# A change to a kernel

A Trainium2 kernel in raw Bass. Each change is traced through the code before it is run; then its result is given, and at the end why.

## The inputs

From the reference program:

~~~python
kernel_name = 'mk_decoder_postln_d1_seqx_r8_bbb4d6'
~~~

The reference program's inputs, by name, type and shape:

~~~text
x: float32 [16, 128, 128]
ctx_1024: float32 [16, 128, 128]
L0_attn_ln_gamma: float32 [128]
L0_attn_ln_beta: float32 [128]
L0_attn_w_qkv: float32 [128, 3072]
L0_attn_w_out: float32 [1024, 128]
L0_attn_b_out: float32 [128]
L0_ffn_gate_w: float32 [128, 8]
L0_ffn_gate_b: float32 [8]
L0_ffn_w1: float32 [8, 128, 512]
L0_ffn_b1: float32 [8, 512]
L0_ffn_w2: float32 [8, 512, 128]
L0_ffn_b2: float32 [8, 128]
L0_ffn_ln_g: float32 [128]
L0_ffn_ln_b: float32 [128]
~~~

## The kernel

This version passes the check below. Parts that the changes do not touch are left out, as marked.

~~~python
import math
from contextlib import ExitStack
import concourse.bass as bass
from concourse import mybir
F32 = mybir.dt.float32
F32R = mybir.dt.float32r
U32 = mybir.dt.uint32
I32 = mybir.dt.int32
ALU = mybir.AluOpType
ACT = mybir.ActivationFunctionType
AX = mybir.AxisListType
B, N, D = 16, 128, 128
H, HD = 16, 64
PAIRS = H // 2
QUADS = H // 4
E, F = 8, 512
FT = F // 128
CHUNK = 512
EPS = 1e-5
INV_TEMP = 1.0 / 0.9
CROSS_SCALE = float(D) ** -0.5
CHUNKS = [0, 2 * CHUNK, CHUNK, 3 * CHUNK, 4 * CHUNK, 5 * CHUNK]
ROPE_CHUNKS = 4
COS, SIN = 0, 1
SLOTS = 128
GROUPS = [(0, 10), (10, B)]
ROUTED = [(0, 5), (5, 8), (8, 10), (10, 13), (13, B)]
GROUP_OF = [0, 0, 0, 1, 1]
LAST_PART = [2, 4]
TOKENS = [N * (n1 - n0) for n0, n1 in GROUPS]
TILES = [(2 * T - E) // SLOTS + E for T in TOKENS]
FIRST = [0, TILES[0]]
ALL_TILES = sum(TILES)
STRIDE = [2048, 1024]
ROWS = [E * S for S in STRIDE]
TAKEN = ALL_TILES * SLOTS
W = D + E
FULL = [T // SLOTS for T in TOKENS]
SCATTERED = [32 * (n1 - n0) for n0, n1 in ROUTED]
RING, LEAD = 8, 4
W_RING = 6
Y_RING = 6
WIDE = 2
SETS = [(n, n + WIDE) for n in range(0, B, WIDE)]
FIRST_SETS = GROUPS[0][1] // WIDE
Z_RING = 3
PAD = 8
def head_of(t, j):
    return 4 * (t // 2) + j, t % 2
def made(count, most):
    return min(count, most)
class Turn:
    def __init__(self, b):
        self.b = b
    def has(self, k):
        return 0 <= self.b + k < B
    def ring(self, k):
        return (self.b + k) % 2
def turns(iteration):
    for b in range(-3, B + 3):
        iteration(Turn(b))
def after(eng, sem, count):
    if count > 0:
        eng.wait_ge(sem, count)
def decoder_kernel(nc, x, ctx_kv, ln_gamma, ln_beta, w_qkv, w_out, b_out, gate_w, gate_b,
                   w1, b1, w2, b2, ffn_g, ffn_b, rope, masks, route, out):
    with ExitStack() as stack:
        def sb(name, shape, dt=F32):
            return stack.enter_context(nc.sbuf_tensor(name, shape, dt))
        def sem(name):
            return stack.enter_context(nc.semaphore(name))
        x_slots = [nc.dram_tensor(f"x_slots_{g}", (ROWS[g], W), F32, kind="Internal").ap() for g in range(2)]
        y_tokens = nc.dram_tensor("y_tokens", (TAKEN + 2 * B * N, D), F32, kind="Internal").ap()
        ps = stack.enter_context(nc.psum_tensor("ps", [128, 8, 512], F32))
        proj_ps = [ps[:, 0, :], ps[:, 1, :]]
        turn_ps = ps[:, 2, :]
        score_ps = [ps[:, 3, :], ps[:, 4, :]]
        probsT_ps = ps[:, 5, :]
        pv_ps = ps[:, 6, :]
# ... lines 80 to 88 left out
        earlier = sb("earlier", [128, 128])
# ... lines 90 to 93 left out
        fills = routes[0:1, 24:36]
        upto = routes[0:1, 36:100].rearrange("p (e o) -> p e o", e=E)
        tile_no = routes[0:1, 100:131]
        tile_row = routes[0:1, 131:162]
        token_row = routes[:, 162:162 + B]
        taken_row = routes[:, 162 + B:162 + B + ALL_TILES]
        ropes = sb("ropes", [128, 2, 2, HD])
        vec_rows = sb("vec_rows", [2 + E * FT, 128])
        vec_cols = sb("vec_cols", [128, 2 + E * FT])
        gamma, beta = vec_cols[:, 0:1], vec_cols[:, 1:2]
        bout_bc = sb("bout_bc", [128, D])
        gateb_bc = sb("gateb_bc", [128, E])
        ffng_bc = sb("ffng_bc", [128, D])
        ffnb_bc = sb("ffnb_bc", [128, D])
        gatew = sb("gatew", [128, E])
        b2_bc = sb("b2_bc", [128, E * D])
        half = sb("half", [128, 1])
        euler = sb("euler", [128, 1])
        hold = sb("hold", [128, 1])
        zeros = sb("zeros", [128, max(FULL) * W])
        wqkv_hi = sb("wqkv_hi", [128, 6, CHUNK], F32R)
        wqkv_lo = sb("wqkv_lo", [128, 6, CHUNK], F32R)
        wout = sb("wout", [128, PAIRS, D])
        w2_sb = sb("w2_sb", [128, E * FT * D])
        wqkv_in = [w2_sb[:, c * CHUNK:(c + 1) * CHUNK] for c in range(6)]
        x_all = sb("x_all", [128, B, W])
        ctx_in = sb("ctx_in", [128, 2, D])
        xc = sb("xc", [128, 2, D])
        xn_f = sb("xn_f", [128, 2, N])
        xn_hi = sb("xn_hi", [128, 2, N], F32R)
        xn_lo = sb("xn_lo", [128, 2, N], F32R)
        rope_cos = sb("rope_cos", [128, 2, CHUNK])
        rope_sin = sb("rope_sin", [128, 2, CHUNK])
        rot = sb("rot", [128, 2, CHUNK])
        rotT = sb("rotT", [128, 2, 2, PAIRS, N])
        v_sb = sb("v_sb", [128, 2, H * HD])
        probs = sb("probs", [128, QUADS, 4, N])
        negmax = sb("negmax", [128, QUADS, 4])
        den = sb("den", [128, QUADS, 4])
        rden = sb("rden", [128, QUADS, 4])
        probsT = sb("probsT", [128, 2, 4, N])
        headsT = sb("headsT", [128, 2, PAIRS, N])
        y1 = sb("y1", [128, D])
        x1 = sb("x1", [128, 2, D])
        x1ctxT = sb("x1ctxT", [128, 2, N])
        cdots = sb("cdots", [128, N])
        cprobs = sb("cprobs", [128, N])
        cprobsT = sb("cprobsT", [128, N])
        cneg = sb("cneg", [128, 2])
        cden = sb("cden", [128, 2])
        y2 = sb("y2", [128, D])
        x2T = sb("x2T", [128, 2, N])
        logits = sb("logits", [128, B, E])
        top = sb("top", [128, B, 8])
        top_at = sb("top_at", [128, B, 8], U32)
        pair_g = sb("pair_g", [128, 4, B])
        hot = sb("hot", [128, 2, B, E])
        sums = [sb(f"sums_{n}", [128, 2 * PAD, E]) for n in range(2)]
        carried = sb("carried", [128, E])
        row_e = sb("row_e", [128, 8, E])
        row_p = sb("row_p", [128, 2, 8, E])
        row_f = sb("row_f", [128, 2, 8])
        rows = sb("rows", [128, 2, B], U32)
        counts = sb("counts", [1, E])
        filled = sb("filled", [1, E, 12])
        tiles_of = sb("tiles_of", [1, E])
        ends_p = sb("ends_p", [1, E, E])
        ends = sb("ends", [1, E])
        past = sb("past", [1, 31, E])
# ... lines 163 to 178 left out
            def __init__(self, name, tiles=1):
                self.stats = sb(name + "_stats", [128, tiles, 6])
                self.mv = sb(name + "_mv", [128, tiles, 2])
                self.veps = sb(name + "_veps", [128, tiles])
                self.rstd = sb(name + "_rstd", [128, tiles])
                self.s_stats = sem(name + "_stats_made")
                self.s_mv = sem(name + "_moments_made")
                self.s_veps = sem(name + "_veps_made")
                self.s_rstd = sem(name + "_rstd_made")
                self.tiles_done = 0
            def moments(self, dve, tiles, at=0):
                k = len(tiles)
                self.tiles_done += k
                for t, tile in enumerate(tiles):
                    dve.bn_stats(self.stats[:, at + t, :], tile).then_inc(self.s_stats, 1)
                dve.wait_ge(self.s_stats, self.tiles_done)
                dve.memset(hold[:, :], 0.0)
                for t in range(k):
                    dve.bn_aggr(self.mv[:, at + t, :], self.stats[:, at + t, :]).then_inc(self.s_mv, 1)
                dve.wait_ge(self.s_mv, self.tiles_done)
                dve.tensor_scalar(self.veps[:, at:at + k], self.mv[:, at:at + k, 1], EPS, None,
                                  ALU.add).then_inc(self.s_veps, 1)
            def root(self, pool, n, k=1, at=0):
                pool.wait_ge(self.s_veps, n)
                pool.tensor_tensor(self.rstd[:, at:at + k], self.veps[:, at:at + k], half[:, :].to_broadcast([128, k]),
                                   ALU.pow).then_inc(self.s_rstd, 1)
        norm_x, norm_1, norm_2 = Norm("norm_x"), Norm("norm_1"), Norm("norm_2")
        norm_f, norm_3 = Norm("norm_f", Z_RING * WIDE), Norm("norm_3", Z_RING * WIDE)
        s_x = [sem("x_first_loaded"), sem("x_rest_loaded")]
        s_first = sem("ident_and_vectors_loaded")
        s_rope = sem("rope_tables_loaded")
        s_bout = sem("b_out_loaded")
        s_const = sem("other_consts_loaded")
        s_wqkv = [sem(f"wqkv_chunk_{c}_loaded") for c in range(6)]
        s_ctx = [sem("ctx_even_loaded"), sem("ctx_odd_loaded")]
        s_w2 = sem("w2_loaded")
        s_cleared = [sem("x_slots_0_cleared"), sem("x_slots_1_cleared")]
        s_turned = sem("three_transposed")
        s_x2T = sem("x2_transposed")
        s_proj = sem("proj_made")
        s_rotT = sem("rot_transposed")
        s_scores = sem("scores_made")
        s_probsT = sem("probs_transposed")
        s_pv = sem("pv_made")
        s_attn = sem("attn_out_made")
        s_dots = sem("cross_dots_made")
        s_cprobsT = sem("cross_probs_transposed")
        s_cross = sem("cross_out_made")
        s_vecT = sem("vec_transposed")
        s_vec = sem("vec_cols_made")
        s_half = sem("half_set")
        s_zeros = sem("zeros_set")
        s_wqkv_lo = [sem("wqkv_lo_made_by_VectorE"), sem("wqkv_lo_made_by_GpSimd")]
        s_xc = sem("xc_made")
        s_roped = sem("rope_products_made")
        s_negmax = sem("negmax_made")
        s_rden = sem("rden_made")
        s_heads = sem("heads_copied")
        s_y1 = sem("y1_made")
        s_x1 = sem("x1_made")
        s_cdots = sem("cross_dots_masked")
        s_cmax = sem("cross_max_made")
        s_cneg = sem("cross_negmax_made")
        s_crden = sem("cross_rden_made")
        s_y2 = sem("y2_made")
        s_x2 = sem("x2_made")
        s_wqkv_hi = sem("wqkv_hi_made")
        s_xn = sem("xn_made")
        s_rotT_sb = sem("rotT_copied")
        s_v = sem("v_copied")
        s_exp = sem("exp_made")
        s_probsT_sb = sem("probsT_copied")
        s_x1ctxT_sb = sem("x1ctxT_copied")
        s_cexp = sem("cross_exp_made")
        s_cprobsT_sb = sem("cross_probsT_copied")
        s_x2T_sb = sem("x2T_copied")
        s_rot = sem("rot_made")
        s_probs = sem("probs_normalised")
        s_biased = sem("x_biased")
        s_xn_lo = sem("xn_lo_made")
        s_logits = sem("logits_made")
        s_logits_sb = sem("logits_copied")
        s_top = sem("largest_found")
        s_where = sem("largest_experts_found")
        s_diff = sem("logit_difference_made")
        s_gexp = sem("gate_exp_made")
# ... lines 265 to 292 left out
        def bcast(v):
            return v.rearrange("(a n) -> a n", a=1).to_broadcast([128, v.shape[0]])
        def group_of(u):
            g = 0 if u < TILES[0] else 1
            return g, u - FIRST[g]
        @block.sync
        def _(sp):
# ... lines 300 to 314 left out
            def clear(g, lo, per):
                dst = x_slots[g][lo:lo + 128 * per].rearrange("(p r) d -> p (r d)", p=128)
                sp.dma_start(dst, zeros[:, 0:per * W]).then_inc(s_cleared[g], 16)
            def clear_group(g, experts):
                for e in experts:
                    clear(g, e * STRIDE[g], FULL[g])
            def iteration(t):
                b = t.b
                if b == -1:
                    sp.wait_ge(s_zeros, 1)
                    clear_group(0, range(0, 4))
                if b == 0:
                    clear_group(0, range(4, E))
                    clear(0, ROWS[0] - SLOTS, 1)
                if b == 1:
                    clear_group(1, range(E))
                    clear(1, ROWS[1] - SLOTS, 1)
                if b == 2:
                    sp.wait_ge(s_wqkv_lo[0], len(VECTOR_LOWS))
                    sp.wait_ge(s_wqkv_lo[1], len(POOL_LOWS))
                    sp.dma_start(w2_sb[:, :].rearrange("p (k d) -> p k d", d=D),
                                 w2.rearrange("e (f p) d -> p (e f) d", p=128)).then_inc(s_w2, 16)
                if t.has(-1):
                    r = t.ring(-1)
                    after(sp, s_cross, b - 2)
                    sp.dma_start(ctx_in[:, r, :], ctx_kv[b - 1]).then_inc(s_ctx[r], 16)
            turns(iteration)
            def load(u):
                g, t = group_of(u)
                n = u % RING
                row = sp.value_load(row_of[g][0:1, t:t + 1]).with_bounds(min_val=0, max_val=ROWS[g] - SLOTS)
                e = sp.value_load(expert_of[g][0:1, t:t + 1]).with_bounds(min_val=0, max_val=E - 1)
                after(sp, s_xt, u - RING + 1)
                after(sp, s_y, u - RING + 1)
                sp.dma_start(x_in[:, n, :], x_slots[g][bass.ds(row, SLOTS), :]).then_inc(s_x_in[n], 16)
                after(sp, s_h, 2 * (u - W_RING) + 2)
                sp.dma_start(w1_in[:, u % W_RING, :], w1.rearrange("e d f -> (e d) f")[bass.ds(e * D, D), :]
                             ).then_inc(s_w1_in[u % W_RING], 16)
            def scattered(tiles):
                for n in range(Y_RING):
                    sp.wait_ge(s_y_out[n], 16 * len(range(n, tiles, Y_RING)))
            def pair(k):
                n0, n1 = SETS[k]
                src = y_tokens[TAKEN + 2 * N * n0:TAKEN + 2 * N * n1].rearrange("(n p j) d -> p n (j d)", p=N, j=2)
                sp.dma_start(y_pair[:, n0:n1, :, :].rearrange("p n j d -> p n (j d)"), src).then_inc(s_paired[k], 16)
            def store(k):
                n0, n1 = SETS[k]
                if k < FIRST_SETS:
                    sp.wait_ge(s_res, k + 1)
                else:
                    sp.wait_ge(s_res_pool, k - FIRST_SETS + 1)
                sp.dma_start(out[n0:n1].rearrange("b p d -> p b d"), res[:, n0:n1, :]).then_inc(s_out, 16)
# ... lines 367 to 371 left out
            for u in range(LEAD, ALL_TILES):
# ... lines 373 to 379 left out
                if PAIRS_AFTER <= u < PAIRS_AFTER + FIRST_SETS:
                    pair(u - PAIRS_AFTER)
            for k in range(FIRST_SETS - 1):
                store(k)
            scattered(ALL_TILES)
            for k in range(FIRST_SETS, len(SETS)):
                pair(k)
            for k in range(FIRST_SETS - 1, len(SETS)):
                store(k)
            sp.wait_ge(s_out, 16 * len(SETS))
        @block.scalar
        def _(act):
# ... lines 392 to 395 left out
            def wqkv_high(c):
                act.wait_ge(s_wqkv[c], 16)
                act.activation(wqkv_hi[:, c, :], wqkv_in[c], ACT.Copy).then_inc(s_wqkv_hi, 1)
            wqkv_high(0)
            wqkv_high(1)
            act.wait_ge(s_vec, 1)
            def turned_copy(u):
                act.wait_ge(s_xt, u + 1)
                act.activation(xT[:, u % 3, :], xt_ps, ACT.Copy).then_inc(s_xt_sb, 1)
            def gelu(u, which, e):
                act.wait_ge(s_h, 2 * u + which + 1)
                for j in range(2):
                    f = 2 * which + j
                    ins = act.activation(g_sb[:, u % 2, f, :], h_ps[which][:, j * SLOTS:(j + 1) * SLOTS], ACT.Gelu,
                                         bias=vec_cols[:, bass.ds(e * FT + (2 + f), 1)])
                ins.then_inc(s_gelu, 1)
            def begin():
                turned_copy(0)
                turned_copy(1)
                act.wait_ge(s_tiles, 1)
                e = act.value_load(expert_of[0][0:1, 0:1]).with_bounds(min_val=0, max_val=E - 1)
                gelu(0, 0, e)
                gelu(0, 1, e)
            def tile(u):
                if u + 1 < ALL_TILES:
                    g, t = group_of(u + 1)
                    if u + 1 == FIRST[1]:
                        act.wait_ge(s_tiles, 2)
                    e = act.value_load(expert_of[g][0:1, t:t + 1]).with_bounds(min_val=0, max_val=E - 1)
                if u + 2 < ALL_TILES:
                    turned_copy(u + 2)
                if u + 1 < ALL_TILES:
                    gelu(u + 1, 0, e)
                    gelu(u + 1, 1, e)
            def drain(b, slot):
                if (b, slot) == BEGIN:
                    begin()
                for u in EARLY.get((b, slot), []):
                    tile(u)
            def exps(b, t):
                act.wait_ge(s_negmax, 4 * b + t + 1)
                after(act, s_probsT, 4 * (b - 1) + t + 1)
                for h in range(4):
                    e = act.activation(probs[:, t, h, :], score_ps[t % 2][:, h * N:(h + 1) * N], ACT.Exp,
                                       bias=negmax[:, t, h:h + 1], accum_out=den[:, t, h:h + 1])
                e.then_inc(s_exp, 1)
            def probsT_copy(b, t):
                act.wait_ge(s_probsT, 4 * b + t + 1)
                after(act, s_pv, 2 * b + t // 2)
                act.activation(probsT[:, t % 2, :, :].rearrange("p a b -> p (a b)"), probsT_ps,
                               ACT.Copy).then_inc(s_probsT_sb, 1)
            def rotT_copy(b, r, c):
                act.wait_ge(s_rotT, 4 * b + c + 1)
                act.activation(rotT[:, r, c % 2, 4 * (c // 2):4 * (c // 2) + 4, :],
                               turn_ps.rearrange("p (a b) -> p a b", a=4), ACT.Copy).then_inc(s_rotT_sb, 1)
            def iteration(t):
                b = t.b
                if t.has(-1):
                    probsT_copy(b - 1, 2)
                if t.has(0):
                    rotT_copy(b, t.ring(0), 2)
                    exps(b, 0)
                if t.has(-2) or t.has(2):
                    act.wait_ge(s_turned, b + 3)
                if t.has(-2):
                    act.activation(x1ctxT[:, :, :].rearrange("p a b -> p (a b)"), turn_ps[:, 0:2 * N],
                                   ACT.Copy).then_inc(s_x1ctxT_sb, 1)
                if t.has(2):
                    after(act, s_proj, 6 * (b + 1))
                    for xn in (xn_f, xn_hi):
                        act.activation(xn[:, t.ring(2), :], turn_ps[:, 2 * N:3 * N], ACT.Identity, bias=beta,
                                       scale=gamma).then_inc(s_xn, 1)
                drain(b, 0)
                if b == -2:
                    for c in range(2, 6):
                        wqkv_high(c)
                if t.has(-1):
                    probsT_copy(b - 1, 3)
                if t.has(0):
                    rotT_copy(b, t.ring(0), 3)
                    exps(b, 1)
                drain(b, 1)
                if t.has(0):
                    probsT_copy(b, 0)
                if t.has(1):
                    rotT_copy(b + 1, t.ring(1), 0)
                if t.has(0):
                    exps(b, 2)
                if t.has(-2):
                    act.wait_ge(s_cneg, b - 1)
                    act.activation(cprobs[:, :], cdots[:, :], ACT.Exp, bias=cneg[:, 1:2], scale=CROSS_SCALE,
                                   accum_out=cden[:, 0:1]).then_inc(s_cexp, 1)
                drain(b, 2)
                if t.has(-3):
                    act.wait_ge(s_x2T, b - 2)
                    act.activation(x2T[:, t.ring(-3), :], turn_ps[:, 0:N], ACT.Copy).then_inc(s_x2T_sb, 1)
                if t.has(0):
                    probsT_copy(b, 1)
                if t.has(1):
                    rotT_copy(b + 1, t.ring(1), 1)
                if t.has(0):
                    exps(b, 3)
                if t.has(-2):
                    act.wait_ge(s_cprobsT, b - 1)
                    act.activation(cprobsT[:, :], turn_ps[:, 0:N], ACT.Copy).then_inc(s_cprobsT_sb, 1)
                if t.has(1):
                    after(act, s_pv, 2 * b)
                    for j in range(2):
                        act.wait_ge(s_proj, 6 * (b + 1) + 5 + j)
                        act.activation(v_sb[:, t.ring(1), j * CHUNK:(j + 1) * CHUNK], proj_ps[j],
                                       ACT.Copy).then_inc(s_v, 1)
                drain(b, 3)
            turns(iteration)
            def gate_first(k):
                n0, n1 = SETS[k]
                act.wait_ge(s_gsteps[0 if k < FIRST_SETS else 1], 3)
                act.wait_ge(s_paired[k], 16)
                after(act, s_z, k - Z_RING + 1)
                for n in range(n0, n1):
                    ins = act.activation(z[:, k % Z_RING, n - n0, :], y_pair[:, n, 0, :], ACT.Copy,
                                         scale=pair_g[:, 2, n:n + 1])
                ins.then_inc(s_gated, 1)
            for u in range(EARLY_TILES, ALL_TILES):
                tile(u)
                for k in MIX_AT:
                    if u == MIX_AT[k]:
                        gate_first(k)
            for k in range(len(MIX_AT), len(SETS)):
                gate_first(k)
        @block.gpsimd
        def _(pool):
            pool.wait_ge(s_half, 1)
            def wqkv_low(c):
                pool.wait_ge(s_wqkv_hi, c + 1)
                pool.tensor_tensor(wqkv_lo[:, c, :], wqkv_in[c], wqkv_hi[:, c, :],
                                   ALU.subtract).then_inc(s_wqkv_lo[1], 1)
            def gate_exp(g):
                pool.wait_ge(s_diff, g + 1)
                n0, n1 = GROUPS[g]
                pool.tensor_tensor(pair_g[:, 1, n0:n1], euler[:, :].to_broadcast([128, n1 - n0]), pair_g[:, 0, n0:n1],
                                   ALU.pow).then_inc(s_gexp, 1)
            def scatter(c, n, j):
                g = GROUP_OF[c]
                pool.wait_ge(s_rows, c + 1)
                pool.wait_ge(s_cleared[g], CLEARED)
                pool.indirect_dma_start(out=x_slots[g], out_offset=bass.IndirectOffsetOnAxis(ap=rows[:, j, n:n + 1], axis=0),
                                        in_=x_all[:, n, :], in_offset=None).then_inc(s_scattered[c], 16)
            def rotate(b, c):
                pool.wait_ge(s_roped, 4 * b + c + 1)
                after(pool, s_rotT, 4 * b + c - 1)
                o = rot[:, c % 2, :].rearrange("p (h s j) -> p h s j", s=2, j=HD // 2)
                co = rope_cos[:, c % 2, :].rearrange("p (h s j) -> p h s j", s=2, j=HD // 2)
                si = rope_sin[:, c % 2, :].rearrange("p (h s j) -> p h s j", s=2, j=HD // 2)
                pool.tensor_tensor(o[:, :, 0, :], co[:, :, 0, :], si[:, :, 1, :], ALU.add)
                pool.tensor_tensor(o[:, :, 1, :], co[:, :, 1, :], si[:, :, 0, :], ALU.add).then_inc(s_rot, 1)
            def normalise(b, t):
                pool.wait_ge(s_rden, 4 * b + t + 1)
                pool.tensor_tensor(probs[:, t, :, :], probs[:, t, :, :],
                                   rden[:, t, :].unsqueeze(2).to_broadcast([128, 4, N]),
                                   ALU.mult).then_inc(s_probs, 1)
            def shift(c):
                n0, n1 = ROUTED[c]
                pool.wait_ge(s_scattered[c], SCATTERED[c])
                pool.tensor_tensor(x_all[:, n0:n1, 0:D], x_all[:, n0:n1, 0:D],
                                   ffnb_bc[:, :].unsqueeze(1).to_broadcast([128, n1 - n0, D]), ALU.add).then_inc(s_shifted, 1)
            def last_norm(k):
                n0, n1 = SETS[k]
                at = k % Z_RING * WIDE
                pool.wait_ge(norm_3.s_rstd, k + 1)
                for i in range(n1 - n0):
                    ins = pool.tensor_scalar(res[:, n0 + i, :], z2[:, k % Z_RING, i, :], norm_3.mv[:, at + i, 0:1],
                                             norm_3.rstd[:, at + i:at + i + 1], ALU.subtract, ALU.mult)
                ins.then_inc(s_res_pool, 1)
            def send(u):
                n = u % Y_RING
                pool.wait_ge(s_y, u + 1)
                pool.indirect_dma_start(out=y_tokens, out_offset=bass.IndirectOffsetOnAxis(ap=y_to[:, n, :], axis=0),
                                        in_=y_out[:, n, :], in_offset=None).then_inc(s_y_out[n], 16)
            def drain(b, slot):
                for c, n, j in SCATTER_AT.get((b, slot), []):
                    scatter(c, n, j)
                if (b, slot) == (B, 0):
                    for c in range(3):
                        shift(c)
                if (b, slot) == (B, 2):
                    gate_exp(0)
                for u in EARLY.get((b, slot), []):
                    send(u)
            def iteration(t):
                b = t.b
                if t.has(-1):
                    normalise(b - 1, 3)
                if t.has(-3):
                    norm_2.root(pool, b - 2)
                if t.has(1):
                    rotate(b + 1, 0)
                if t.has(0):
                    normalise(b, 0)
                drain(b, 0)
                if t.has(1):
                    rotate(b + 1, 1)
                if b == -1:
                    for c in POOL_LOWS[1:]:
                        wqkv_low(c)
                if t.has(2):
                    pool.wait_ge(s_xn, 2 * (b + 3))
                    pool.tensor_tensor(xn_lo[:, t.ring(2), :], xn_f[:, t.ring(2), :], xn_hi[:, t.ring(2), :],
                                       ALU.subtract).then_inc(s_xn_lo, 1)
                if t.has(0):
                    normalise(b, 1)
                drain(b, 1)
                if t.has(3):
                    norm_x.root(pool, b + 4)
                if b == -2:
                    wqkv_low(POOL_LOWS[0])
                if t.has(1):
                    rotate(b + 1, 2)
                if t.has(-1):
                    norm_1.root(pool, b)
                if t.has(0):
                    normalise(b, 2)
                drain(b, 2)
                if t.has(1):
                    rotate(b + 1, 3)
                if t.has(2):
                    if b == -2:
                        pool.wait_ge(s_bout, 16)
                    pool.wait_ge(s_xc, b + 3)
                    pool.tensor_tensor(x_all[:, b + 2, 0:D], x_all[:, b + 2, 0:D], bout_bc[:, :], ALU.add).then_inc(s_biased, 1)
                drain(b, 3)
# ... lines 626 to 652 left out
        def _(dve):
# ... lines 654 to 659 left out
            def rope_products(b, c):
                dve.wait_ge(s_proj, 6 * b + c + 1)
                after(dve, s_rot, 4 * b + c - 1)
                p = proj_ps[c % 2].rearrange("p (h j) -> p h j", j=HD)
                for kind, dst in ((COS, rope_cos), (SIN, rope_sin)):
                    table = ropes[:, c % 2, kind, :].unsqueeze(1).to_broadcast([128, CHUNK // HD, HD])
                    ins = dve.tensor_tensor(dst[:, c % 2, :].rearrange("p (h j) -> p h j", j=HD), p, table, ALU.mult)
                ins.then_inc(s_roped, 1)
            def row_max(b, t):
                dve.wait_ge(s_scores, 4 * b + t + 1)
                dve.tensor_reduce(negmax[:, t, :], score_ps[t % 2].rearrange("p (h k) -> p h k", h=4), AX.X,
                                  ALU.max, negate=True).then_inc(s_negmax, 1)
            def recip(b, t):
                dve.wait_ge(s_exp, 4 * b + t + 1)
                dve.reciprocal(rden[:, t, :], den[:, t, :]).then_inc(s_rden, 1)
            def heads_copy(b, r, o):
                dve.wait_ge(s_pv, 2 * b + o + 1)
                dve.tensor_copy(headsT[:, r, 4 * o:4 * o + 4, :].rearrange("p a b -> p (a b)"),
                                pv_ps).then_inc(s_heads, 1)
            def normed(norm, n, dst, src):
                dve.wait_ge(norm.s_rstd, n)
                return dve.tensor_scalar(dst, src, norm.mv[:, 0, 0:1], norm.rstd[:, 0:1], ALU.subtract, ALU.mult)
            def logits_copy(n):
                dve.wait_ge(s_logits, n + 1)
                dve.tensor_tensor(logits[:, n, :], logits_ps, gateb_bc[:, :], ALU.add).then_inc(s_logits_sb, 1)
            def find_largest(n):
                dve.wait_ge(s_logits_sb, n + 1)
                dve.max(top[:, n, :], logits[:, n, :]).then_inc(s_top, 1)
            def find_experts(n):
                dve.wait_ge(s_top, n + 1)
                dve.max_index(top_at[:, n, :], top[:, n, :], logits[:, n, :]).then_inc(s_where, 1)
            def mark_experts(c):
                n0, n1 = ROUTED[c]
                full = [128, 2, n1 - n0, E]
                dve.wait_ge(s_where, n1)
                dve.tensor_tensor(hot[:, :, n0:n1, :], iota8.unsqueeze(1).unsqueeze(1).to_broadcast(full),
                                  top_at[:, n0:n1, 0:2].rearrange("p n j -> p j n").unsqueeze(3).to_broadcast(full),
                                  ALU.is_equal).then_inc(s_choice[c], 1)
            def add_marks(c):
                n0, n1 = ROUTED[c]
                k = n1 - n0
                at, count, steps = SUMS[c]
                dve.wait_ge(s_choice[c], 1)
                dve.tensor_tensor(x_all[:, n0:n1, D:W], hot[:, 1, n0:n1, :],
                                  token_row[:, n0:n1].unsqueeze(2).to_broadcast([128, k, E]), ALU.add)
                if at > PAD:
                    dve.wait_ge(s_choice[c - 1], 2 + SUMS[c - 1][2])
                    dve.tensor_copy(sums[0][:, PAD, :], carried[:, :])
                dve.tensor_tensor(sums[0][:, at:at + k, :], hot[:, 0, n0:n1, :], hot[:, 1, n0:n1, :],
                                  ALU.add).then_inc(s_choice[c], 1)
            def sum_step(c, step):
                at, count, steps = SUMS[c]
                src, dst = sums[step % 2], sums[(step + 1) % 2]
                lo, hi, back = PAD, PAD + count, 1 << step
                dve.wait_ge(s_choice[c], 2 + step)
                ins = dve.tensor_tensor(dst[:, lo:hi, :], src[:, lo:hi, :], src[:, lo - back:hi - back, :], ALU.add)
                ins.then_inc(s_choice[c] if step < steps - 1 else s_summed, 1)
            def carry_sum(c):
                at, count, steps = SUMS[c]
                dve.wait_ge(s_summed, c + 1)
                dve.tensor_copy(carried[:, :], sums[steps % 2][:, PAD + count - 1, :]).then_inc(s_choice[c], 1)
            def take_ranks(c):
                n0, n1 = ROUTED[c]
                k = n1 - n0
                dve.wait_ge(s_rank, c + 1)
                if COUNTED[c]:
                    dve.tensor_copy(counts[:, :], count_ps[0:1, :]).then_inc(s_tsteps[GROUP_OF[c]], 1)
                dve.tensor_tensor(row_e[:, 0:k, :], rank_ps[:, 0:k * E].rearrange("p (n e) -> p n e", e=E),
                                  first_row[GROUP_OF[c]].unsqueeze(1).to_broadcast([128, k, E]), ALU.add).then_inc(s_rsteps[c], 1)
            def pick_rows(c):
                n0, n1 = ROUTED[c]
                k = n1 - n0
                dve.wait_ge(s_rsteps[c], 1)
                dve.tensor_tensor(row_p[:, :, 0:k, :], hot[:, :, n0:n1, :],
                                  row_e[:, 0:k, :].unsqueeze(1).to_broadcast([128, 2, k, E]), ALU.mult).then_inc(s_rsteps[c], 1)
            def make_rows(c):
                n0, n1 = ROUTED[c]
                dve.wait_ge(s_rsteps[c], 2)
                dve.tensor_reduce(row_f[:, :, 0:n1 - n0], row_p[:, :, 0:n1 - n0, :], AX.X, ALU.add).then_inc(s_rsteps[c], 1)
                dve.wait_ge(s_rsteps[c], 3)
                dve.tensor_copy(rows[:, :, n0:n1], row_f[:, :, 0:n1 - n0]).then_inc(s_rows, 1)
            def count_tiles(g):
                K = FULL[g]
                dve.wait_ge(s_tsteps[g], 1)
                dve.tensor_tensor(filled[:, :, 0:K], counts[:, :].unsqueeze(2).to_broadcast([1, E, K]),
                                  fills[:, 0:K].unsqueeze(1).to_broadcast([1, E, K]), ALU.is_gt).then_inc(s_tsteps[g], 1)
                dve.wait_ge(s_tsteps[g], 2)
                dve.tensor_reduce(tiles_of[:, :], filled[:, :, 0:K], AX.X, ALU.add).then_inc(s_tsteps[g], 1)
                dve.wait_ge(s_tsteps[g], 3)
                dve.tensor_tensor(ends_p[:, :, :], upto, tiles_of[:, :].unsqueeze(1).to_broadcast([1, E, E]),
                                  ALU.mult).then_inc(s_tsteps[g], 1)
                dve.wait_ge(s_tsteps[g], 4)
                dve.tensor_reduce(ends[:, :], ends_p[:, :, :], AX.X, ALU.add).then_inc(s_tsteps[g], 1)
            def place_tiles(g):
                T = TILES[g]
                dve.wait_ge(s_tsteps[g], 5)
                dve.tensor_tensor(past[:, 0:T, :], tile_no[:, 0:T].unsqueeze(2).to_broadcast([1, T, E]),
                                  ends[:, :].unsqueeze(1).to_broadcast([1, T, E]), ALU.is_ge).then_inc(s_tsteps[g], 1)
                dve.wait_ge(s_tsteps[g], 6)
                dve.tensor_reduce(tile_e[:, 0:T], past[:, 0:T, :], AX.X, ALU.add)
                dve.tensor_tensor(past_p[:, 0:T, :], past[:, 0:T, :], tiles_of[:, :].unsqueeze(1).to_broadcast([1, T, E]),
                                  ALU.mult).then_inc(s_tsteps[g], 1)
                dve.wait_ge(s_tsteps[g], 7)
                dve.tensor_reduce(tile_s[:, 0:T], past_p[:, 0:T, :], AX.X, ALU.add).then_inc(s_tsteps[g], 1)
                dve.tensor_scalar(expert_of[g][:, :], tile_e[:, 0:T], float(E - 1), None, ALU.min)
            def list_tiles(g):
                T = TILES[g]
                dve.wait_ge(s_tsteps[g], 8)
                dve.scalar_tensor_tensor(tile_r[:, 0:T], tile_s[:, 0:T], -float(SLOTS), tile_row[:, 0:T], ALU.mult,
                                         ALU.add).then_inc(s_tsteps[g], 1)
                dve.wait_ge(s_tsteps[g], 9)
                dve.scalar_tensor_tensor(tile_s[:, 0:T], tile_e[:, 0:T], float(STRIDE[g]), tile_r[:, 0:T], ALU.mult,
                                         ALU.add).then_inc(s_tsteps[g], 1)
                dve.wait_ge(s_tsteps[g], 10)
                dve.tensor_scalar(row_of[g][:, :], tile_s[:, 0:T], float(ROWS[g] - SLOTS), None, ALU.min).then_inc(s_tiles, 1)
            def gate_difference(g):
                n0, n1 = GROUPS[g]
                dve.wait_ge(s_top, n1)
                dve.tensor_tensor(pair_g[:, 0, n0:n1], top[:, n0:n1, 1], top[:, n0:n1, 0], ALU.subtract).then_inc(s_diff, 1)
            def gate_pair(g):
                n0, n1 = GROUPS[g]
                dve.wait_ge(s_gexp, g + 1)
                d, e, g0, g1 = (pair_g[:, j, n0:n1] for j in range(4))
                dve.tensor_scalar(d, e, 1.0, None, ALU.add).then_inc(s_gsteps[g], 1)
                dve.wait_ge(s_gsteps[g], 1)
                dve.reciprocal(g0, d).then_inc(s_gsteps[g], 1)
                dve.wait_ge(s_gsteps[g], 2)
                dve.tensor_tensor(g1, e, g0, ALU.mult).then_inc(s_gsteps[g], 1)
            def tile(u):
                g, t = group_of(u)
                n = u % Y_RING
                if t == 0:
                    dve.wait_ge(s_tiles, g + 1)
                e = dve.value_load(expert_of[g][0:1, t:t + 1]).with_bounds(min_val=0, max_val=E - 1)
                dve.wait_ge(s_oe, u + 1)
                after(dve, s_y_out[n], 16 * (u // Y_RING))
                dve.tensor_tensor(y_to[:, n, :], x_in[:, u % RING, bass.ds(e + D, 1)], taken_row[:, u:u + 1], ALU.max)
                dve.tensor_tensor(y_out[:, n, :], oe_ps[u % 2], b2_bc[:, bass.ds(e * D, D)], ALU.add).then_inc(s_y, 1)
# ... lines 798 to 827 left out
            def wqkv_low(c):
                dve.wait_ge(s_wqkv_hi, c + 1)
                dve.tensor_tensor(wqkv_lo[:, c, :], wqkv_in[c], wqkv_hi[:, c, :],
                                  ALU.subtract).then_inc(s_wqkv_lo[0], 1)
            def iteration(t):
# ... lines 833 to 861 left out
                if t.has(-2):
                    dve.wait_ge(s_dots, b - 1)
                    dve.tensor_tensor(cdots[:, :], small_ps, cmask[:, :], ALU.add).then_inc(s_cdots, 1)
                    dve.wait_ge(s_cdots, b - 1)
                    dve.tensor_reduce(cneg[:, 0:1], cdots[:, :], AX.X, ALU.max, negate=True).then_inc(s_cmax, 1)
                    dve.wait_ge(s_cmax, b - 1)
                    dve.tensor_scalar(cneg[:, 1:2], cneg[:, 0:1], CROSS_SCALE, None, ALU.mult).then_inc(s_cneg, 1)
# ... lines 869 to 877 left out
                if t.has(3):
                    dve.wait_ge(s_x[0 if b + 3 < 2 else 1], 16)
                    norm_x.moments(dve, [x_all[:, b + 3, 0:D]])
                if t.has(0):
# ... lines 882 to 915 left out
            def mix(k):
                n0, n1 = SETS[k]
                dve.wait_ge(s_gated, k + 1)
                for n in range(n0, n1):
                    cell = z[:, k % Z_RING, n - n0, :]
                    ins = dve.scalar_tensor_tensor(cell, y_pair[:, n, 1, :], pair_g[:, 3, n:n + 1], cell, ALU.mult, ALU.add)
                ins.then_inc(s_mixed, 1)
            def centre(k):
                at = k % Z_RING * WIDE
                dve.wait_ge(s_mixed, k + 1)
                norm_f.moments(dve, [z[:, k % Z_RING, i, :] for i in range(WIDE)], at)
                for i in range(WIDE):
                    ins = dve.scalar_tensor_tensor(z1[:, k % Z_RING, i, :], z[:, k % Z_RING, i, :],
                                                   norm_f.mv[:, at + i, 0:1], ffng_bc[:, :], ALU.subtract, ALU.mult)
                ins.then_inc(s_z, 1)
            def add_residual(k):
                n0, n1 = SETS[k]
                at = k % Z_RING * WIDE
                dve.wait_ge(norm_f.s_rstd, k + 1)
                dve.wait_ge(s_shifted, 3 if k < FIRST_SETS else len(ROUTED))
                dve.wait_ge(s_z, k + 1)
                if k - Z_RING >= FIRST_SETS:
# ... lines 938 to 944 left out
            def last_norm(k):
                n0, n1 = SETS[k]
                at = k % Z_RING * WIDE
                dve.wait_ge(norm_3.s_rstd, k + 1)
                for i in range(WIDE):
                    ins = dve.tensor_scalar(res[:, n0 + i, :], z2[:, k % Z_RING, i, :], norm_3.mv[:, at + i, 0:1],
                                            norm_3.rstd[:, at + i:at + i + 1], ALU.subtract, ALU.mult)
                ins.then_inc(s_res, 1)
# ... lines 953 to 997 left out
        def _(pe):
            pe.wait_ge(s_first, 16 * 4)
            pe.transpose(probsT_ps[:, 0:2 + E * FT], vec_rows[:, :], ident[0:2 + E * FT, 0:2 + E * FT]).then_inc(s_vecT, 1)
            def project(b, r, c):
                if c == 0:
                    pe.wait_ge(s_xn_lo, b + 1)
                if c < 2:
                    after(pe, s_v, 2 * b + c - 1)
                else:
                    pe.wait_ge(s_roped, 4 * b + c - 1)
                if b == 0:
                    engine = 0 if c in VECTOR_LOWS else 1
                    pe.wait_ge(s_wqkv_lo[engine], (VECTOR_LOWS, POOL_LOWS)[engine].index(c) + 1)
                pe.matmul(proj_ps[c % 2], xn_hi[:, r, :], wqkv_hi[:, c, :], start=True, stop=False)
                pe.matmul(proj_ps[c % 2], xn_hi[:, r, :], wqkv_lo[:, c, :], start=False, stop=False)
                pe.matmul(proj_ps[c % 2], xn_lo[:, r, :], wqkv_hi[:, c, :], start=False,
                          stop=True).then_inc(s_proj, 1)
            def turned_copied(b):
                after(pe, s_x1ctxT_sb, made(b - 1, B))
                after(pe, s_xn, made(2 * (b + 3), 2 * B))
            def transpose_rot(b, c):
                pe.wait_ge(s_rot, 4 * b + c + 1)
                after(pe, s_rotT_sb, 4 * b + c)
                if c == 0:
                    turned_copied(b - 1)
                if c == 1:
                    after(pe, s_x2T_sb, b - 3)
                if c == 2:
                    after(pe, s_cprobsT_sb, b - 2)
                if c == 3:
                    turned_copied(b)
                for p in range(4):
                    ins = pe.transpose(turn_ps[:, p * N:(p + 1) * N], rot[:, c % 2, p * 128:(p + 1) * 128], ident[:, :])
                ins.then_inc(s_rotT, 1)
            def turn_three(t):
                b = t.b
                after(pe, s_rotT_sb, made(4 * b + 3, 4 * B))
                after(pe, s_cprobsT_sb, made(b - 2, B))
                turned_copied(b - 1)
                if t.has(-2):
                    pe.wait_ge(s_x1, b - 1)
                    pe.wait_ge(s_ctx[t.ring(-2)], 16 * (b // 2))
                    pe.transpose(turn_ps[:, 0:N], x1[:, t.ring(-2), :], ident[:, :])
                    ins = pe.transpose(turn_ps[:, N:2 * N], ctx_in[:, t.ring(-2), :], ident[:, :])
                if t.has(2):
                    pe.wait_ge(s_xc, b + 3)
                    ins = pe.transpose(turn_ps[:, 2 * N:3 * N], xc[:, t.ring(2), :], ident[:, :])
                ins.then_inc(s_turned, 1)
            def scores(b, r, t):
                pe.wait_ge(s_rotT_sb, 4 * b + (2 if t < 2 else 4))
                after(pe, s_exp, 4 * b + t - 1)
                for j in range(4):
                    pair, side = head_of(t, j)
                    rows_ = slice(HD * side, HD * side + HD)
                    ins = pe.matmul(score_ps[t % 2][:, j * N:(j + 1) * N], rotT[rows_, r, 0, pair, :],
                                    rotT[rows_, r, 1, pair, :], start=True, stop=True)
                ins.then_inc(s_scores, 1)
            def transpose_probs(b, t):
                pe.wait_ge(s_probs, 4 * b + t + 1)
                after(pe, s_probsT_sb, 4 * b + t)
                for j in range(4):
                    ins = pe.transpose(probsT_ps[:, j * N:(j + 1) * N], probs[:, t, j, :], ident[:, :])
                ins.then_inc(s_probsT, 1)
            def values(b, r, o):
                pe.wait_ge(s_probsT_sb, 4 * b + 2 * o + 2)
                pe.wait_ge(s_v, 2 * b + 2)
                after(pe, s_heads, 2 * b + o)
                for j in range(8):
                    quad = 2 * o + j % 2
                    pair, side = head_of(quad, j // 2)
                    h = 2 * pair + side
                    ins = pe.matmul(pv_ps[HD * side:HD * side + HD, (j // 2) * N:(j // 2 + 1) * N],
                                    v_sb[:, r, h * HD:(h + 1) * HD], probsT[:, quad % 2, j // 2, :],
                                    start=True, stop=True)
                ins.then_inc(s_pv, 1)
            def router(n, r):
                pe.wait_ge(s_x2T_sb, n + 1)
                pe.wait_ge(s_y1, made(n + 3, B))
                pe.wait_ge(s_cdots, made(n + 2, B))
                if n + 3 in RANKED:
                    pe.wait_ge(s_rsteps[RANKED.index(n + 3)], 1)
                pe.matmul(logits_ps, x2T[:, r, :], gatew[:, :], start=True, stop=True).then_inc(s_logits, 1)
            def ranks(c):
                n0, n1 = ROUTED[c]
                k = n1 - n0
                at, count, steps = SUMS[c]
                summed = sums[steps % 2]
                pe.wait_ge(s_summed, c + 1)
                before = summed[:, at - 1:at - 1 + k, :].rearrange("p n e -> p (n e)")
                for j in range(2):
                    chosen = hot[:, j, n0:n1, :].rearrange("p n e -> p (n e)")
                    pe.matmul(rank_ps[:, 0:k * E], earlier[:, :], chosen, start=(j == 0), stop=False)
                ins = pe.matmul(rank_ps[:, 0:k * E], ones[:, :], before, start=False, stop=True)
                if COUNTED[c]:
                    ins = pe.matmul(count_ps, ones[:, :], summed[:, PAD + count - 1, :], start=True, stop=True)
                ins.then_inc(s_rank, 1)
            def turn_tile(u):
                n = u % RING
                pe.wait_ge(s_x_in[n], 16 * (u // RING + 1))
                after(pe, s_xt_sb, u)
                pe.transpose(xt_ps, x_in[:, n, 0:D], ident[:, :]).then_inc(s_xt, 1)
            def hidden(u, which):
                n = u % W_RING
                if which == 0:
                    pe.wait_ge(s_xt_sb, u + 1)
                    pe.wait_ge(s_w1_in[n], 16 * (u // W_RING + 1))
                after(pe, s_gelu, 2 * (u - 1) + which + 1)
                for j in range(2):
                    f = 2 * which + j
                    ins = pe.matmul(h_ps[which][:, j * SLOTS:(j + 1) * SLOTS], w1_in[:, n, f * 128:(f + 1) * 128],
                                    xT[:, u % 3, :], start=True, stop=True)
                ins.then_inc(s_h, 1)
            def expert_out(u, which, e):
                pe.wait_ge(s_gelu, 2 * u + which + 1)
                if which == 0:
                    after(pe, s_y, u - 1)
                    if u == 1:
                        pe.wait_ge(s_probsT_sb, 4 * B)
                for j in range(2):
                    f = 2 * which + j
                    ins = pe.matmul(oe_ps[u % 2], g_sb[:, u % 2, f, :], w2_sb[:, bass.ds(e * F + f * D, D)],
                                    start=(f == 0), stop=(f == FT - 1))
                if which == 1:
                    ins.then_inc(s_oe, 1)
            def begin():
                pe.wait_ge(s_v, 2 * B)
                pe.wait_ge(s_exp, 4 * B)
                pe.wait_ge(s_w2, 16)
                turn_tile(0)
                turn_tile(1)
                hidden(0, 0)
                hidden(0, 1)
# ... lines 1130 to 1142 left out
            def drain(b, slot):
                if (b, slot) == BEGIN:
                    pe.wait_ge(s_tiles, 1)
                    begin()
                for u in EARLY.get((b, slot), []):
                    tile(u)
            def iteration(t):
# ... lines 1150 to 1157 left out
                if t.has(-3):
                    pe.wait_ge(s_cprobsT_sb, b - 2)
                    after(pe, s_y1, made(b - 1, B))
                    after(pe, s_logits_sb, b - 3)
                    pe.matmul(small_ps, cprobsT[:, :], ctx_in[:, t.ring(-3), :], start=True, stop=True).then_inc(s_cross, 1)
                if t.has(1):
                    project(b + 1, t.ring(1), 0)
# ... lines 1165 to 1174 left out
                if t.has(-2):
                    pe.wait_ge(s_x1ctxT_sb, b - 1)
                    after(pe, s_y2, b - 2)
                    pe.matmul(small_ps, x1ctxT[:, 0, :], x1ctxT[:, 1, :], start=True, stop=True).then_inc(s_dots, 1)
                if t.has(1):
                    project(b + 1, t.ring(1), 2)
# ... lines 1181 to 1193 left out
                if t.has(-1):
# ... lines 1195 to 1198 left out
                    if b in RANKED[0:3]:
                        ranks(RANKED.index(b))
                    for p in range(PAIRS):
                        ins = pe.matmul(small_ps, headsT[:, t.ring(-1), p, :], wout[:, p, :], start=(p == 0),
                                        stop=(p == PAIRS - 1))
                    ins.then_inc(s_attn, 1)
                if b == RANKED[3]:
                    pe.wait_ge(s_cdots, B)
                    ranks(3)
                if t.has(-3):
                    pe.wait_ge(s_x2, b - 2)
                    after(pe, s_rotT_sb, made(4 * (b + 1) + 1, 4 * B))
                    turned_copied(b)
                    pe.transpose(turn_ps[:, 0:N], x_all[:, b - 3, 0:D], ident[:, :]).then_inc(s_x2T, 1)
                drain(b, 2)
                if t.has(0):
# ... lines 1215 to 1220 left out
                if t.has(-2):
                    pe.wait_ge(s_cexp, b - 1)
                    after(pe, s_rotT_sb, made(4 * (b + 1) + 2, 4 * B))
                    after(pe, s_x2T_sb, b - 2)
                    pe.transpose(turn_ps[:, 0:N], cprobs[:, :], ident[:, :]).then_inc(s_cprobsT, 1)
                if t.has(-3):
                    router(b - 3, t.ring(-3))
# ... lines 1228 to 1233 left out
VECTOR_LOWS, POOL_LOWS = [0, 2, 3], [1, 4, 5]
CONSTS = 16 * 9
CLEARED = 16 * (E + 1)
ROUTE_COLS = 162 + B + ALL_TILES
SUMS = [(PAD, 5, 3), (PAD + 1, 4, 2), (PAD + 1, 3, 2), (PAD, 3, 2), (PAD + 1, 4, 2)]
BEGIN = (B, 0)
EARLY = {(B, 1): [0], (B, 2): [1, 2], (B, 3): [3], (B + 1, 0): [4], (B + 1, 1): [5], (B + 1, 2): [6], (B + 1, 3): [7],
         (B + 2, 0): [8], (B + 2, 1): [9], (B + 2, 2): [10], (B + 2, 3): [11]}
EARLY_TILES = 12
LATE = 12
CHOSEN = [n1 + 3 for n0, n1 in ROUTED[0:4]]
RANKED = [first + 1 for first in CHOSEN]
SCATTER_AT = {(10, 0): [(0, 0, 0)], (10, 1): [(0, 0, 1)], (10, 2): [(0, 1, 0)], (10, 3): [(0, 1, 1)],
# ... lines 1247 to 1252 left out
COUNTED = [False, False, True, False, True]
SHIFT_AT = 27
PAIRS_AFTER = 37
MIX_AT = {0: 33, 1: 36, 2: 39, 3: 42}
_INS = ['x', 'ctx_1024', 'L0_attn_ln_gamma', 'L0_attn_ln_beta', 'L0_attn_w_qkv', 'L0_attn_w_out', 'L0_attn_b_out',
        'L0_ffn_gate_w', 'L0_ffn_gate_b', 'L0_ffn_w1', 'L0_ffn_b1', 'L0_ffn_w2', 'L0_ffn_b2', 'L0_ffn_ln_g',
        'L0_ffn_ln_b']
def shape_constants():
    import numpy as np
    inv = (1.0 / 10000.0 ** (np.arange(0, HD, 2, dtype=np.float32) / np.float32(HD))).astype(np.float32)
    angle = np.arange(N, dtype=np.float32)[:, None] * inv[None, :]
    sin, cos = np.sin(angle), np.cos(angle)
    table = np.stack([np.concatenate([cos, cos], 1), np.concatenate([sin, -sin], 1)], 1)
    rope = np.stack([table * np.float32(HD ** -0.5), table], 1).astype(np.float32)
    masks = np.zeros((3, 128, 128), np.float32)
    masks[0] = np.eye(128)
# ... lines 1269 to 1279 left out
def kernel(**inputs):
# ... lines 1281 to 1287 left out
    for name, a in given:
        arrays[f"in_{name}_dram"] = a
        args.append(nc.dram_tensor(f"in_{name}_dram", a.shape, _mybir.dt.from_np(a.dtype), kind="ExternalInput").ap())
    args.append(nc.dram_tensor("out_0_dram", (B, N, D), F32, kind="ExternalOutput").ap())
# ... lines 1292 to 1295 left out
~~~

## The check

Each version is built for the chip and then run in the instruction-level simulator with its race detector on. The run must end, and the outputs must be finite and agree with the reference within bounds. A version can fail by a data race, a semaphore race, a deadlock, NaN or inf, wrong values, a read of memory that it has not written, or a refusal by the build. The simulator fills memory that was never written with NaN and refuses most reads of bytes that still belong to an earlier tile.

## Change 1, to the kernel above

~~~diff
--- before.py
+++ after.py
@@ -125,7 +125,8 @@
         rope_cos = sb("rope_cos", [128, 2, CHUNK])
         rope_sin = sb("rope_sin", [128, 2, CHUNK])
         rot = sb("rot", [128, 2, CHUNK])
-        rotT = sb("rotT", [128, 2, 2, PAIRS, N])
+        qT = sb("qT", [128, 2, 2, PAIRS, N])
+        kT = sb("kT", [128, 2, PAIRS, N])
         v_sb = sb("v_sb", [128, 2, H * HD])
         probs = sb("probs", [128, QUADS, 4, N])
         negmax = sb("negmax", [128, QUADS, 4])
@@ -227,6 +228,7 @@
         s_vecT = sem("vec_transposed")
         s_vec = sem("vec_cols_made")
         s_half = sem("half_set")
+        s_blank = sem("other_heads_blanked")
         s_zeros = sem("zeros_set")
         s_wqkv_lo = [sem("wqkv_lo_made_by_VectorE"), sem("wqkv_lo_made_by_GpSimd")]
         s_xc = sem("xc_made")
@@ -446,8 +448,13 @@
                                ACT.Copy).then_inc(s_probsT_sb, 1)
             def rotT_copy(b, r, c):
                 act.wait_ge(s_rotT, 4 * b + c + 1)
-                act.activation(rotT[:, r, c % 2, 4 * (c // 2):4 * (c // 2) + 4, :],
-                               turn_ps.rearrange("p (a b) -> p a b", a=4), ACT.Copy).then_inc(s_rotT_sb, 1)
+                turned = turn_ps.rearrange("p (a b) -> p a b", a=4)
+                four = slice(4 * (c // 2), 4 * (c // 2) + 4)
+                if c % 2:
+                    act.activation(kT[:, r, four, :], turned, ACT.Copy).then_inc(s_rotT_sb, 1)
+                else:
+                    act.activation(qT[0:HD, r, 0, four, :], turned[0:HD], ACT.Copy)
+                    act.activation(qT[HD:128, r, 1, four, :], turned[HD:128], ACT.Copy).then_inc(s_rotT_sb, 1)
             def iteration(t):
                 b = t.b
                 if t.has(-1):
@@ -524,6 +531,9 @@
                 gate_first(k)
         @block.gpsimd
         def _(pool):
+            pool.memset(qT[HD:128, :, 0, :, :], 0.0)
+            pool.memset(qT[0:HD, :, 1, :, :], 0.0).then_inc(s_blank, 1)
+            pool.wait_ge(s_blank, 1)
             pool.wait_ge(s_half, 1)
             def wqkv_low(c):
                 pool.wait_ge(s_wqkv_hi, c + 1)
@@ -1046,11 +1056,12 @@
             def scores(b, r, t):
                 pe.wait_ge(s_rotT_sb, 4 * b + (2 if t < 2 else 4))
                 after(pe, s_exp, 4 * b + t - 1)
+                if b == 0 and t == 0:
+                    pe.wait_ge(s_blank, 1)
                 for j in range(4):
                     pair, side = head_of(t, j)
-                    rows_ = slice(HD * side, HD * side + HD)
-                    ins = pe.matmul(score_ps[t % 2][:, j * N:(j + 1) * N], rotT[rows_, r, 0, pair, :],
-                                    rotT[rows_, r, 1, pair, :], start=True, stop=True)
+                    ins = pe.matmul(score_ps[t % 2][:, j * N:(j + 1) * N], qT[:, r, side, pair, :], kT[:, r, pair, :],
+                                    start=True, stop=True)
                 ins.then_inc(s_scores, 1)
             def transpose_probs(b, t):
                 pe.wait_ge(s_probs, 4 * b + t + 1)
~~~

### Trace

1. The diff, hunk by hunk.
 - SBUF: `rotT` [128,2,2,8,128] goes; `qT` [128,2,2,8,128] and `kT` [128,2,8,128] come.
 - One new semaphore, `s_blank`.
 - ScalarE `rotT_copy`: odd chunks copy to `kT`. Even chunks use two half-partition copies to `qT`, the second incrementing `s_rotT_sb`.
 - GpSimd: two memsets of the other halves of `qT`, one increment, one own wait.
 - TensorE `scores`: a wait on `s_blank` at b=0, t=0. Operands span 128 partitions, and `side` is an index of `qT`.

2. Chunk meaning. `CHUNKS = [0, 2*CHUNK, CHUNK, 3*CHUNK, ...]` makes c=0,2 the q columns and c=1,3 the k columns. The old index `c % 2` put q at 0 and k at 1, and `scores` used 0 as stationary and 1 as moving. The new `kT` takes c=1 (pairs 0..3) and c=3 (pairs 4..7). `qT` takes c=0 and c=2 with the same `four`. The mapping is kept.

3. Does the 128-row product equal the 64-row one? For side 0, `qT[:, r, 0, pair]` holds q in rows 0..63 and zeros in 64..127. For side 1 it holds zeros in 0..63 and q in 64..127. `kT` holds both heads of the pair, all finite and written. The foreign half adds 0·k = 0. At t=0, j=0 `head_of` gives (0,0); at t=3, j=3 it gives (7,1), inside 8 pairs. The values are right.

4. Who writes each byte first? The memsets `qT[HD:128, :, 0, :, :]` and `qT[0:HD, :, 1, :, :]` cover both ring slots. The ScalarE copies write `qT[0:HD, r, 0]` and `qT[HD:128, r, 1]`, so the two writers never overlap. The blank halves are never rewritten, and one blanking serves all 16 batches.

5. Does one increment on the second memset also cover the first? The Trainium skill's GPSIMD page says each core starts the next instruction after finishing its share of the previous one, and that completion needs all eight cores. When the second memset is complete, every core has finished the first. `s_blank` therefore reaches 1 with both halves written. TensorE waits for it before its first score matmul and its later matmuls follow in program order. The memsets wait on nothing, so this cannot deadlock.

6. The two ScalarE copies share one increment on the second. ScalarE is strict FIFO, and `exps` already puts its increment on the last of four. Counts stay one per chunk: for b=0, t=0 needs `s_rotT_sb` ≥ 2 and t=2 needs ≥ 4; for b=15, t=3 needs 64. The four chunks per batch provide exactly these. `transpose_rot` and `turn_three` also see an increment only after both reads of `turn_ps`.

7. Reuse of a ring slot: chunks 0 and 1 of batch b+1 are copied in iteration b and chunks 2 and 3 in iteration b+1, into the slot of b-1. The copies of b+1 wait `s_rotT` from transposes that TensorE issues after the scores of b-1, and matmuls complete in program order. That chain is the same for `qT` and `kT`. Nothing is lost with the split.

8. Operands: ScalarE reads PSUM partitions 64..127 in fp32 and writes SBUF partitions 64..127, which is legal. GpSimd touches SBUF only. Stationary [128,128] and moving [128,128], fp32, give 128 columns per matmul; four of them fill 512 columns, one bank. All are legal. Each score matmul has `start=True`; clearing bits does not clear data, and nothing accumulates later.

9. Space: growth is 16384 + 8192 − 16384 = 8192 bytes per partition. The skill's SBUF page gives 224 − 16, about 208 KiB usable. Is the kernel near it? TOKENS are 1280 and 768, so TILES are 27 and 19, in all 46. Visible allocations of the old version:
 - `earlier` 512, `routes` about 896, `ropes` 1024, `vec_rows` 512, `vec_cols` 136, broadcasts and `gatew` 1600, `b2_bc` 4096, three small 12, `zeros` 5440: 14228.
 - `wqkv_hi` and `wqkv_lo` 24576, `wout` 4096, `w2_sb` 16384: 59284.
 - `x_all` 8704, `ctx_in` and `xc` 2048, three `xn` 3072, rope and `rot` 12288, `rotT` 16384: 101780.
 - `v_sb` 8192, `probs` 8192, small 192, `probsT` 4096, `headsT` 8192: 130644.
 - `y1` to `x2T` 5648, logits, top and gates 1792, `hot` and `sums` 2048, rows 992, counts to `past` 1728: 142852.

10. The remaining buffers, the norms apart, are allocated in omitted lines, but their shapes follow from use:
 - `past_p` and the tile lists about 1732, `x_in` 4352, `w1_in` 12288, `xT` 1536, `g_sb` 4096, `y_out` and `y_to` 3096: 169952.
 - `y_pair` 16384, `z`, `z1`, `z2` 9216, `res` 8192: 203744.
 - `ident`, `cmask`, `ones` 1536, norms about 600: about 205880.

 The old version fits with about 7000 bytes spare. The new one needs about 214070, about 1,200 above the limit of about 212,800.

11. Could an omitted line alias one of these and make room? For `z`, `z1` and `z2` the waits argue against it: `gate_first` waits only on `s_z` before rewriting `z`, while `z1` may still await `add_residual` and `z2` may await `last_norm`. For `res`, `y_pair` or `w1_in`, an alias over dead attention buffers cannot be excluded. The one printed alias, `wqkv_in` over `w2_sb`, saves 12288 bytes. Without it the unaliased sum would be 218168, over the limit, so that alias was necessary if the rest is separate. Had `res` also been aliased, the sum would be 209976 and the `wqkv_in` alias needless. This points to separate buffers, though the allocations themselves are left out.

12. Semaphores: one is added. The printed ones and their arrays come to less than the 256 on the core, of which some are reserved, so this limit looks safe.

13. Weighing: ordering, values and initialisation all close. The riskiest new access is the TensorE read of the blanked half of `qT`, closed by `pe.wait_ge(s_blank, 1)`. The remaining fault is space: 8192 added bytes against about 7000 free, met when the tensors are allocated, before anything runs. The forecast is a build refusal for lack of SBUF, held with moderate confidence because an unseen alias of a little over 1 KiB would turn it into a pass.

Verdict before the run: the build refuses it (chance of passing: 42 in 100).

### Result

The version passed the check. It also gave the right result on a Trainium2 chip.

## Why change 1 passed

A near version failed with a data race:

~~~text
RaceCondition: Serialization hazard (Pool instruction with Q7 core 0 writing SBUF partitions 64-79 then Pool instruction with Q7 core 4 writing SBUF partitions 64-79): the earlier instruction is Pool instruction #5 and engine Pool is only synchronized with Pool instructions through #4 when the current instruction issues; two Q7 cores both reading, or both writing, the same 16 SBUF partitions at the same time can corrupt data and hang the Pool engine (seen on trn2 hardware). Make the Pool engine wait for the earlier instruction's completion before it issues the current one.
Earlier instruction:
[cut]
~~~

From that version to this one:

~~~diff
--- before.py
+++ after.py
@@ -534,4 +534,5 @@
             pool.memset(qT[HD:128, :, 0, :, :], 0.0)
             pool.memset(qT[0:HD, :, 1, :, :], 0.0).then_inc(s_blank, 1)
+            pool.wait_ge(s_blank, 1)
             pool.wait_ge(s_half, 1)
             def wqkv_low(c):
~~~

The riskiest place is GpSimd's start. `pool.memset(qT[HD:128, :, 0, :, :], 0.0)` begins at partition 64. Cores are counted from the operand's start, so core 0 writes partitions 64-79. In a later 128-partition instruction starting at 0, core 4 writes those partitions. The message gives the rule: two Q7 cores must not both write the same 16 partitions at once, even at different addresses, and GpSimd must wait for the earlier instruction's completion.

The added `pool.wait_ge(s_blank, 1)` supplies that wait. The increment sits on the second memset. That memset starts at 0 and uses the same first four cores, each of which finishes its share of the first memset before starting the second. One increment therefore covers both.

Without the line, the near version raced: instruction #5, core 0 writing 64-79, then core 4. Instruction #5 is likely the first memset. The later one is likely the `ALU.pow` of `norm_x.root` at b=-3, the first full-width write printed after it. Its waits, `s_half` and `s_veps`, concern other work and say nothing about the memsets. The wait in `scores` holds only TensorE.

The other risks close too: `s_blank` guards the matmuls' first read of the blank halves, and the foreign half adds zero times a finite k.

The trace in hindsight. Steps 10, 11 and 13 went wrong. The allocations listed in step 9 do add up to 142852 bytes, which becomes 151044 with the 8192 added. The rest of the 205880, the norms apart, was inferred from use as if each buffer had its own bytes. Step 11 treated `wqkv_in` over `w2_sb` as a sign that space was otherwise short, but an alias does not have to be necessary to be written. The build accepted the kernel, so the total of about 214070 and the limit of about 212,800 cannot both hold; which of them was off is not shown. The printed lines could not form a total, and so could not support a refusal.

Step 5 asked only whether one increment covers both memsets for TensorE. No step traced `pool.wait_ge(s_blank, 1)`, the added GpSimd wait that step 1 listed, and step 13 named the TensorE read as the riskiest access and called ordering closed without it. The start at `HD`, 64, beside the full-width `self.rstd` write in `root` showed that different cores serve partitions 64-79. The absence of shared bytes between writers, noted in step 4 for ScalarE, does not settle this hazard.

To carry over. When a change adds a GpSimd compute instruction starting above partition 0, count the Q7 cores from that start and check that GpSimd itself waits for its completion, or has an explicit drain, before an instruction that puts another core on the same 16 partitions, both reading or both writing. A space total built on guessed separate allocations does not support a forecast of refusal.
